# A change to a kernel

A Trainium2 kernel in raw Bass. Each change is traced through the code before it is run; then its result is given, and at the end why.

## The inputs

The reference program's inputs, by name, type and shape:

~~~text
x: float32 [3125, 128]
src: int32 [100000]
dst: int32 [100000]
edge_attr_64: float32 [100000, 64]
L0_gnn_W1a: float32 [128, 256]
L0_gnn_b1a: float32 [256]
L0_gnn_W2a: float32 [256, 256]
L0_gnn_b2a: float32 [256]
L0_gnn_W1b: float32 [256, 256]
L0_gnn_b1b: float32 [256]
L0_gnn_W2b: float32 [256, 128]
L0_gnn_b2b: float32 [128]
L1_gnn_W1: float32 [128, 256]
L1_gnn_att_l1: float32 [4, 64]
L1_gnn_att_r1: float32 [4, 64]
L1_gnn_b1: float32 [256]
L1_gnn_W2: float32 [256, 128]
L1_gnn_att_l2: float32 [4, 32]
L1_gnn_att_r2: float32 [4, 32]
L1_gnn_b2: float32 [128]
L2_gnn_gcn_w: float32 [4, 128, 128]
L2_gnn_gcn_b: float32 [4, 128]
L2_gnn_gru_w_ih: float32 [4, 384, 128]
L2_gnn_gru_w_hh: float32 [4, 384, 128]
L2_gnn_gru_b_ih: float32 [4, 384]
L2_gnn_gru_b_hh: float32 [4, 384]
L3_gnn_W1: float32 [64, 128]
L3_gnn_b1: float32 [128]
L3_gnn_W2: float32 [128, 128]
L3_gnn_b2: float32 [128]
L3_gnn_W3: float32 [128, 128]
L3_gnn_b3: float32 [128]
L3_gnn_W4: float32 [128, 128]
L3_gnn_b4: float32 [128]
~~~

## The kernel

This version passes the check below. Parts that the changes do not touch are left out, as marked.

~~~python
from contextlib import ExitStack
import concourse.bass as bass
from concourse import mybir
P = 128
N_NODES = 3125
NT = -(-N_NODES // P)
NP = NT * P
E = 100000
STEP = 2 * P
NC = -(-E // STEP) * 2
EP = NC * P
PAD_DST = 4095
NSTEP = NC // 2
LASTS = -(-NSTEP // P)
P_BITS = 7
WIN_BITS = 5
WIN = 1 << WIN_BITS
NWIN = NP // WIN
PER = P // WIN
KEYS = NT * WIN
KEYS_L = -(-NT // 2) * WIN
# ... lines 22 to 24 left out
GW = GT * P
HW = GW // 2
# ... lines 27 to 36 left out
ds = bass.ds
BIG = 1.0e30
ROUND = 8388608.0
def rows(ap, t, n=1):
    return ap[ds(t * P, n * P), :].rearrange("(n p) w -> p n w", p=P)
# ... lines 42 to 48 left out
    def sb(self, name, shape, dt=F32):
        return self.ctx.enter_context(self.nc.sbuf_tensor(name + self.tag, shape, dt))
    def ps(self, name, shape, dt=F32):
        return self.ctx.enter_context(self.nc.psum_tensor(name + self.tag, shape, dt))
    def sem(self, name):
        self.sems.append(self.nc.alloc_semaphore(name + self.tag))
        return self.sems[-1]
    def clear(self):
        if self.sems:
            self.nc.all_engine_barrier()
            self.nc.clear_and_free_semaphores(self.sems)
            self.nc.all_engine_barrier()
def make_constants(nc, K, D):
    with ExitStack() as ctx:
        m = Mem(nc, ctx)
        last = m.sb("a_last", [P, LASTS], I32)
        lastf = m.sb("a_lastf", [P, LASTS])
        edge = m.sb("a_edge", [P, NWIN + 1])
        over = m.sb("a_over", [P, LASTS, NWIN + 1], BF16)
        ones = m.sb("a_ones", [P, 1], BF16)
        row = m.sb("a_row", [1, NWIN + 1])
        wins = m.sb("a_wins", [1, NWIN + 1])
        far = m.sb("a_far", [P, FARS], I32)
        farf = m.sb("a_farf", [P, FARS])
        tile_edge = m.sb("a_tile_edge", [P, NT + 1])
        past = m.sb("a_past", [P, FARS, NT + 1], BF16)
        pcount = m.ps("a_pcount", [P, BANK])
        pstep = m.ps("a_pstep", [P, BANK])
        loaded, ready, counted, summed = (m.sem(f"a_{n}") for n in ("loaded", "ready", "counted", "summed"))
        with nc.Block() as block:
            @block.sync
            def _(sp):
                sp.dma_start(last[:, :], D["last_dst"]).then_inc(loaded, 16)
                sp.dma_start(far[:, :], D["far_dst"]).then_inc(loaded, 16)
            @block.gpsimd
            def _(pool):
                pool.iota(tile_edge[:, :], pattern=[[P, NT + 1]], base=0, channel_multiplier=0,
                          allow_small_or_imprecise_dtypes=True)
                pool.iota(edge[:, :], pattern=[[WIN, NWIN + 1]], base=0, channel_multiplier=0,
                          allow_small_or_imprecise_dtypes=True).then_inc(ready, 1)
                pool.iota(wins[:, :], pattern=[[1, NWIN + 1]], base=0, channel_multiplier=0,
                          allow_small_or_imprecise_dtypes=True).then_inc(ready, 1)
                pool.memset(K["identf"][:, :], 0.0).then_inc(ready, 1)
                pool.wait_ge(ready, 3)
                pool.affine_select(out=K["identf"][:, :], in_=K["identf"][:, :], compare_op=ALU.not_equal,
                                   fill=1.0, base=0, pattern=[[-1, P]], channel_multiplier=1).then_inc(ready, 1)
            @block.vector
            def _(dve):
                dve.memset(ones[:, :], 1.0)
                dve.wait_ge(loaded, 32)
                dve.tensor_copy(lastf[:, :], last[:, :])
                dve.tensor_copy(farf[:, :], far[:, :])
                dve.drain()
                dve.wait_ge(ready, 2)
                for k in range(LASTS):
                    dve.tensor_scalar(over[:, k, :], edge[:, :], lastf[:, k:k + 1], None, ALU.is_gt)
                for k in range(FARS):
                    dve.tensor_scalar(past[:, k, :], tile_edge[:, :], farf[:, k:k + 1], None, ALU.is_gt)
                dve.drain().then_inc(counted, 1)
                dve.wait_ge(ready, 4)
                dve.tensor_copy(K["identb"][:, :], K["identf"][:, :])
                dve.wait_ge(summed, 1)
                dve.tensor_tensor(row[:, :], pcount[0:1, 0:NWIN + 1], wins[:, :], ALU.add)
                dve.drain()
                dve.tensor_copy(K["bounds"][:, :], row[:, :])
                dve.tensor_copy(K["steps"][:, :], pstep[0:1, 0:NT + 1])
                dve.drain()
            @block.tensor
            def _(pe):
                pe.wait_ge(counted, 1)
                for k in range(LASTS):
                    mm = pe.matmul(pcount[0:1, 0:NWIN + 1], ones[:, :], over[:, k, :], start=(k == 0), stop=(k == LASTS - 1))
                for k in range(FARS):
                    mm = pe.matmul(pstep[0:1, 0:NT + 1], ones[:, :], past[:, k, :], start=(k == 0), stop=(k == FARS - 1))
                mm.then_inc(summed, 1)
def build_counts(nc, K, D, AT):
    with ExitStack() as ctx:
        m = Mem(nc, ctx)
        dst = m.sb("b_dst", [P, NC], I32)
        src = m.sb("b_src", [P, NC], I32)
        bits = m.sb("b_bits", [P, NC], I32)
        lof = m.sb("b_lof", [P, NC + 4 * NWIN])
        keyf = m.sb("b_keyf", [P, NC + 4 * NWIN])
# ... lines 132 to 139 stand in the diff
            m.sem(f"b_{n}") for n in ("loaded", "ready", "picked", "used", "closed", "moved", "diag"))
        halves = ((0, 0, KEYS_L), (1, KEYS_L, KEYS))
        real = slice(2 * NWIN, 2 * NWIN + NC)
        flat = AT[:, :, :].rearrange("p j d -> p (j d)")
        def bounds(eng, w):
            lo = eng.value_load(K["bounds"][0:1, ds(w, 1)], min_val=0, max_val=NSTEP + NWIN)
            hi = eng.value_load(K["bounds"][0:1, ds(w + 1, 1)], min_val=1, max_val=NSTEP + NWIN)
            return lo, hi
        with nc.Block() as block:
            @block.sync
            def _(sp):
                sp.dma_start(dst[:, :], D["dst_pc"]).then_inc(loaded, 16)
                sp.dma_start(src[:, :], D["src_pc"]).then_inc(loaded, 16)
            @block.gpsimd
            def _(pool):
                pool.iota(lanef[:, :], pattern=[[1, KEYS]], base=0, channel_multiplier=0,
                          allow_small_or_imprecise_dtypes=True).then_inc(ready, 1)
                pool.iota(base[:, :], pattern=[[KEYSPAN, NWIN]], base=0, channel_multiplier=0,
                          allow_small_or_imprecise_dtypes=True).then_inc(ready, 1)
                with pool.Fori(0, NT) as t:
                    pool.wait_ge(moved, t * (2 * PER) + 2 * PER + 2)
                    block_ = flat[:, ds(t * (NP + P), P)]
                    pool.tensor_tensor(block_, block_, K["identb"][:, :], ALU.add).then_inc(diag, 1)
                pool.wait_ge(diag, NT)
# ... lines 164 to 170 stand in the diff
                dve.tensor_scalar(bits[:, :], src[:, :], P - 1, None, ALU.bitwise_and)
                dve.drain()
                dve.tensor_copy(lof[:, real], bits[:, :])
                dve.drain()
                dve.tensor_scalar(bits[:, :], src[:, :], P_BITS, None, ALU.arith_shift_right)
                dve.drain()
                dve.tensor_scalar(keyf[:, real], bits[:, :], float(WIN), None, ALU.mult)
                dve.drain()
                dve.tensor_scalar(bits[:, :], dst[:, :], WIN - 1, None, ALU.bitwise_and)
                dve.drain()
                dve.tensor_tensor(keyf[:, real], keyf[:, real], bits[:, :], ALU.add)
                dve.drain()
                dve.tensor_scalar(bits[:, :], dst[:, :], WIN_BITS, None, ALU.arith_shift_right)
                dve.drain()
                dve.scalar_tensor_tensor(out=keyf[:, real], in0=bits[:, :], scalar=float(KEYSPAN), in1=keyf[:, real],
                                         op0=ALU.mult, op1=ALU.add)
                dve.drain().then_inc(ready, 1)
                with dve.Fori(0, NT) as t:
                    for q in range(PER):
# ... lines 190 to 200 stand in the diff
                act.sem_inc(moved, 2)
                with act.Fori(0, NT) as t:
                    for q in range(PER):
                        act.wait_ge(closed, t * PER + q + 1)
                        for h, lo, hi in halves:
                            act.activation(AT[:, lo // WIN:hi // WIN, ds(t * P + q * WIN, WIN)],
                                           acc[q % 2][:, h, 0:hi - lo].rearrange("p (j d) -> p j d", d=WIN),
                                           ACT.Copy).then_inc(moved, 1)
            @block.tensor
            def _(pe):
                pe.wait_ge(ready, 3)
                with pe.Fori(0, NT) as t:
                    for q in range(PER):
# ... lines 214 to 231 stand in the diff
    with ExitStack() as ctx:
        m = Mem(nc, ctx)
        NB = 2 if width <= P else 1
        stage = m.sb("s_stage", [P, NB, GT, width])
        loaded = [m.sem(f"s_loaded{b}") for b in range(NB)]
        hi, rest, mid, rest2, lo = (m.sem(f"s_{n}") for n in ("hi", "rest", "mid", "rest2", "lo"))
        with nc.Block() as block:
            @block.sync
            def _(sp):
                for g in range(NG):
                    if g >= NB:
                        sp.wait_ge(lo, g - NB + 1)
                    sp.dma_start(stage[:, g % NB, :, :], rows(source, g * GT, GT)).then_inc(loaded[g % NB], 16)
            @block.scalar
            def _(act):
                for g in range(NG):
                    part = [parts[:, k, g * GT:(g + 1) * GT, :] for k in range(SPLIT)]
                    if scale is None:
                        act.wait_ge(loaded[g % NB], 16 * (g // NB + 1))
                    else:
                        act.wait_ge(rest, 2 * g + 1)
                    act.activation(part[0], stage[:, g % NB, :, :], ACT.Copy).then_inc(hi, 1)
                    act.wait_ge(rest, 2 * g + 2)
                    act.activation(part[1], stage[:, g % NB, :, :], ACT.Copy).then_inc(mid, 1)
                    act.wait_ge(rest2, g + 1)
                    act.activation(part[2], stage[:, g % NB, :, :], ACT.Copy).then_inc(lo, 1)
            @block.vector
            def _(dve):
                for g in range(NG):
                    part = [parts[:, k, g * GT:(g + 1) * GT, :] for k in range(SPLIT)]
                    s = stage[:, g % NB, :, :]
                    if scale is not None:
                        dve.wait_ge(loaded[g % NB], 16 * (g // NB + 1))
                        dve.tensor_tensor(s, s, scale[:, g * GT:(g + 1) * GT].unsqueeze(2).broadcast_to([P, GT, width]),
                                          ALU.mult).then_inc(rest, 1)
                    else:
                        dve.sem_inc(rest, 1)
                    dve.wait_ge(hi, g + 1)
                    dve.tensor_tensor(s, s, part[0], ALU.subtract).then_inc(rest, 1)
                    dve.wait_ge(mid, g + 1)
                    dve.tensor_tensor(s, s, part[1], ALU.subtract).then_inc(rest2, 1)
def sum_neighbours(pe, AT, parts, banks, f, g, half):
    for j in range(NT):
        for k in range(SPLIT):
            mm = pe.matmul(banks, parts[:, k, j, f * P:(f + 1) * P], AT[:, j, ds(g * GW + half * HW, HW)],
                           start=(j == 0 and k == 0), stop=(j == NT - 1 and k == SPLIT - 1))
    return mm
def norm_stats(dve, y, stats, mv, n):
    for u in range(n):
        dve.bn_stats(stats[:, u, :], y[:, u, :])
    dve.drain()
    for u in range(n):
        dve.bn_aggr(mv[:, u, :], stats[:, u, :])
    dve.drain()
    dve.tensor_scalar(mv[:, 0:n, 1], mv[:, 0:n, 1], 1e-5, None, ALU.add)
    return dve.drain()
def norm_apply(dve, y, mv, n):
    dve.reciprocal(mv[:, 0:n, 1], mv[:, 0:n, 1])
    dve.drain()
    for u in range(n):
        dve.tensor_scalar(y[:, u, :], y[:, u, :], mv[:, u, 0:1], mv[:, u, 1:2], ALU.subtract, ALU.mult)
    return dve.drain()
def gin_conv(nc, K, D, AT, tag, source, fb, w1, b1, w2, b2, ow, target, residual, keep=None, outdeg=None):
    with ExitStack() as ctx:
        m = Mem(nc, ctx)
        parts = m.sb(f"{tag}_parts", [P, SPLIT, NT, fb * P], BF16)
        split_rows(nc, source, fb * P, parts)
        w1s = m.sb(f"{tag}_w1", [P, fb, 2 * P])
        w2s = m.sb(f"{tag}_w2", [P, 2, ow])
        b1s = m.sb(f"{tag}_b1", [P, 2])
        b2s = m.sb(f"{tag}_b2", [P, ow])
        hid = m.sb(f"{tag}_hid", [P, 2, GW])
        y = m.sb(f"{tag}_y", [P, GT, ow])
        stats = m.sb(f"{tag}_stats", [P, GT, 6])
        mv = m.sb(f"{tag}_mv", [P, GT, 2])
        pa = [m.ps(f"{tag}_pa{i}", [P, BANK]) for i in range(4)]
        pb = [m.ps(f"{tag}_pb{i}", [P, BANK]) for i in range(4)]
        weights, resid, summed, sums_out, hidden, hidden_out, made, taken, var, dev, done, stored, kept = (
            m.sem(f"{tag}_{n}") for n in ("weights", "resid", "summed", "sums_out", "hidden", "hidden_out", "made",
                                          "taken", "var", "dev", "done", "stored", "kept"))
        NS = 2 * fb
        with nc.Block() as block:
            @block.sync
            def _(sp):
# ... lines 316 to 323 left out
                with sp.Fori(0, NG) as g:
# ... lines 325 to 333 left out
            def _(pe):
                pe.wait_ge(weights, 64)
                with pe.Fori(0, NG) as g:
# ... lines 337 to 341 left out
                    for o in range(2):
                        for half in range(2):
                            for k in range(fb):
                                mm = pe.matmul(pb[2 * o + half][:, 0:HW], w1s[:, k, o * P:(o + 1) * P],
                                               hid[:, k, half * HW:(half + 1) * HW], start=(k == 0), stop=(k == fb - 1))
                    mm.then_inc(hidden, 1)
                    pe.wait_ge(hidden_out, 4 * (g + 1))
                    for u in range(GT):
                        if u == 4:
                            pe.wait_ge(taken, g * GT + 2)
                        for k in range(2):
                            mm = pe.matmul(pa[u % 4][:, 0:ow], hid[:, k, u * P:(u + 1) * P], w2s[:, k, :],
                                           start=(k == 0), stop=(k == 1))
                        mm.then_inc(made, 1)
            @block.scalar
            def _(act):
                act.wait_ge(weights, 64)
                with act.Fori(0, NG) as g:
# ... lines 360 to 368 left out
            def _(dve):
                dve.sem_inc(taken, 1)
                dve.wait_ge(weights, 64)
                with dve.Fori(0, NG) as g:
                    if outdeg is not None:
                        for u in range(GT):
                            dve.tensor_reduce(outdeg[:, ds(g * GT + u, 1)], AT[:, ds(g * GT + u, 1), :], AX_X, ALU.add)
# ... lines 376 to 397 left out
SC = 400
G = 4
# ... lines 400 to 402 left out
NPAIR = NBLK * BP
NROW = NBLK * ROWS
ECH = (NPAIR - NT + 1) * G
FARS = -(-ECH // G // P)
# ... lines 407 to 410 left out
def edge_tables(nc, K, D):
    with ExitStack() as ctx:
# ... lines 413 to 429 left out
        count = m.sb("p_count", [1, NPAIR])
# ... lines 431 to 440 left out
        with nc.Block() as block:
# ... lines 442 to 466 left out
            def _(pool):
                pool.iota(tiles[:, :], pattern=[[1, NT + 1]], base=0, channel_multiplier=0,
                          allow_small_or_imprecise_dtypes=True)
                pool.iota(count[:, :], pattern=[[1, NPAIR]], base=0, channel_multiplier=0,
# ... lines 471 to 475 left out
            def _(dve):
# ... lines 477 to 483 left out
                for t in range(1, NT):
                    dve.scalar_tensor_tensor(out=tile[:, :], in0=count[:, :], scalar=bound[0:1, t:t + 1], in1=tile[:, :],
# ... lines 486 to 489 left out
                for t in range(NT):
                    b = dve.value_load(boundi[0:1, t:t + 1], min_val=t, max_val=NPAIR - NT + t)
                    dve.tensor_scalar(rel[:, ds(b * G, NROW)], dst[:, ds((b - t) * G, NROW)], float(t * P), -1.0,
# ... lines 493 to 517 left out
            def _(act):
# ... lines 519 to 521 left out
                for t in range(NT):
                    b = act.value_load(boundi[0:1, t:t + 1], min_val=t, max_val=NPAIR - NT + t)
                    act.activation(near[:, ds(b * G, NROW)], src[:, ds((b - t) * G, NROW)], ACT.Copy)
# ... lines 525 to 531 left out
            def _(pe):
                pe.wait_ge(placed, 1)
                for i in range(2):
                    for q in range(4 * i, min(4 * i + 4, NQ)):
                        mm = pe.transpose(pt[i][:, q - 4 * i, :], rel[:, q * P:(q + 1) * P], K["identf"][:, :])
                    mm.then_inc(turned, 1)
# ... lines 538 to 540 left out
                for w in range(2):
                    mm = pe.transpose(pr[:, w, :], whole[:, w, :], K["identf"][:, :])
                mm.then_inc(back, 1)
def attention(nc, K, D, source, fin, w, att_l, att_r, bias, ch, target, elu):
    FB = fin // P
    wd = HEADS * ch
    RING = wd + 2 * HEADS
# ... lines 548 to 551 left out
    with ExitStack() as ctx:
# ... lines 553 to 555 left out
        acc = m.sb("t_acc", [P, NT, RING])
        biasb = m.sb("t_bias", [P, wd])
        with ExitStack() as ctx2:
# ... lines 559 to 573 left out
            weights, turned, xt_out, xw_made, xw_out, prods, sums, sig, own_in, hi, mid, lo, rest1, rest2, stored = (
                m2.sem(f"t_{n}") for n in ("weights", "turned", "xt_out", "xw_made", "xw_out", "prods", "sums", "sig",
                                           "own_in", "hi", "mid", "lo", "rest1", "rest2", "stored"))
            loaded = [m2.sem(f"t_loaded{b}") for b in range(2)]
            NX = GT * FB
            with nc.Block() as block:
# ... lines 580 to 595 left out
                def _(pe):
                    pe.wait_ge(weights, 64)
                    for g in range(NG):
# ... lines 599 to 605 left out
                        for u in range(GT):
                            if g * GT + u >= 2:
                                pe.wait_ge(xw_out, g * GT + u - 1)
                            for k in range(FB):
                                mm = pe.matmul(pxw[u % 2][:, 0:wd], xt[:, k, u * P:(u + 1) * P], ws[:, k, :],
                                               start=(k == 0), stop=(k == FB - 1))
                            mm.then_inc(xw_made, 1)
                @block.scalar
                def _(act):
                    act.wait_ge(weights, 64)
                    for g in range(NG):
# ... lines 617 to 631 left out
                        act.activation(parts[:, 0, span, :], line[:, b, :, 0:wd], ACT.Copy).then_inc(hi, 1)
# ... lines 633 to 635 left out
                        act.activation(parts[:, 2, span, :], rest[:, :, :], ACT.Copy).then_inc(lo, 1)
# ... lines 637 to 650 left out
                def _(dve):
                    dve.memset(acc[:, :, :], 0.0)
                    for g in range(NG):
                        span = slice(g * GT, (g + 1) * GT)
                        xw = line[:, g % 2, :, 0:wd]
                        dve.wait_ge(hi, g + 1)
                        if g:
                            dve.wait_ge(lo, g)
# ... lines 659 to 684 left out
                    dve.wait_ge(lo, NG)
                    dve.drain()
        with ExitStack() as ctx2:
            m2 = Mem(nc, ctx2)
            edge_passes(nc, K, D, m2, ch, xrows, parts, side, acc)
# ... lines 690 to 697 left out
        with nc.Block() as block:
# ... lines 699 to 717 left out
            def _(dve):
                own = acc[:, :, wd + HEADS:RING]
                dve.tensor_tensor(total[:, :, :], acc[:, :, wd:wd + HEADS], own, ALU.add)
                dve.drain()
                dve.tensor_scalar(alone[:, :, :], total[:, :, :], 0.0, None, ALU.is_equal)
# ... lines 723 to 730 left out
                for g in range(NG):
# ... lines 732 to 741 left out
                    dve.tensor_tensor(y[:, b, :, :], y[:, b, :, :], acc[:, span, 0:wd], ALU.add)
# ... lines 743 to 755 left out
def edge_passes(nc, K, D, m, ch, xrows, parts, side, acc):
    wd = HEADS * ch
    RING = wd + 2 * HEADS
# ... lines 759 to 763 left out
    HALF = ROWS // 2
# ... lines 765 to 774 left out
    lane = m.sb("e_lane", [P, 1])
# ... lines 776 to 789 left out
    before = m.sb("e_before", [1, P])
    after = m.sb("e_after", [1, P])
# ... lines 792 to 812 left out
    def steps(eng, step):
        step(-1, 1, -1, True, False, False, False)
        step(0, 0, 0, True, True, False, True)
        with eng.Fori(0, (NBLK - 4) // 2) as j:
# ... lines 817 to 832 left out
    with m.nc.Block() as block:
        @block.sync
        def _(sp):
            def load(k, s):
                if not isinstance(k, int):
                    sp.wait_ge(scored, k * NGRP - NGRP + 2)
                sp.dma_start(near[:, s, :], D["near"][:, ds(k * ROWS, ROWS)]).then_inc(near_in[s], 16)
                if not isinstance(k, int):
                    sp.wait_ge(picked, (k - 1) * (ROWS // DT))
                sp.dma_start(relb[:, s, :], D["place"].rearrange("(o r) e -> o (r e)", o=1)[
                    0:1, ds((k * ROWS + 1) * P, ROWS * P)].broadcast_to([P, ROWS * P])).then_inc(rows_in[s], 16)
                if not isinstance(k, int):
                    sp.wait_ge(owned, k - 1)
                for h in range(HEADS):
                    sp.dma_start(reset[h * ROWS:(h + 1) * ROWS, s, :], D["reset"][ds(k * ROWS, ROWS), :]).then_inc(block_in[s], 16)
                sp.dma_start(carry[0:1, s, :, :, :].rearrange("o w h r -> o (w h r)"), D["carry"][ds(k, 1), :]).then_inc(block_in[s], 16)
                sp.dma_start(starts[:, s, :], D["starts"][:, ds(k * ROWS, ROWS)]).then_inc(block_in[s], 16)
                sp.dma_start(mask[:, s, :], D["mask"][:, ds(k * ROWS, ROWS)]).then_inc(block_in[s], 16)
            load(0, 0)
            load(1, 1)
            with sp.Fori(0, NBLK // 2 - 1) as j:
# ... lines 854 to 856 left out
        def _(pool):
            pool.iota(lane[:, :], pattern=[[1, 1]], base=0, channel_multiplier=1,
# ... lines 859 to 871 left out
            with pool.Fori(0, NBLK // 2 - 1) as j:
# ... lines 873 to 875 left out
        def _(pe):
            def fetch(k, s, i, part, t):
                for x in range(XB):
# ... lines 879 to 886 left out
                    for n in range(SPLIT):
                        mm = pe.matmul(px[g % 2][:, x * wd:(x + 1) * wd], pick[:, 1 - s, r, :],
                                       parts[:, n, ds(t, 1), :].rearrange("p o c -> p (o c)"), start=(n == 0), stop=(n == SPLIT - 1))
                    if x == XB - 1:
                        mm.then_inc(summed, 1)
                    mm = pe.matmul(pside[r // HALF][:, r % HALF, :, :].rearrange("p n w -> p (n w)"), pick[:, 1 - s, r, :],
                                   side[:, ds(t, 1), :, :].rearrange("p o n w -> p (o n w)"), start=True, stop=True)
                    if r % HALF == HALF - 1:
                        mm.then_inc(side_out, 1)
# ... lines 896 to 914 left out
            def turn_pick(p, s, q):
                when(pe, pick_out, p)
                for c in range(G):
                    mm = pe.transpose(pturn[:, c, :], pick[:, s, q * G + c, :], K["identb"][:, :])
                mm.then_inc(pick_turned, 1)
            def apply(p, k, s, q):
# ... lines 921 to 924 left out
                for c in range(G):
                    mm = pe.matmul(psum[q % 2][:, 0:RING], whole_pick[:, q % 2, c, :], ring[:, s, q * G + c, :],
                                   start=(c == 0), stop=(c == G - 1))
                mm.then_inc(applied, 1)
            chain = {2: turn, 3: line_up, 4: stand_up, 5: turn_top, 8: spread_fade}
            def step(k, s, h, scores, maxima, prev, cur):
                for i in range(BP):
                    if scores:
                        t = pe.value_load(K["pair_tile"][0:1, ds((k + 1) * BP + i, 1)], min_val=0, max_val=NT - 1)
# ... lines 934 to 973 left out
        def _(dve):
            def pick_rows(k, s, u, uses):
# ... lines 976 to 978 left out
                dve.tensor_scalar(pick[:, s, u * DT:(u + 1) * DT, :],
                                  relb[:, s, u * DT * P:(u + 1) * DT * P].rearrange("p (r e) -> p r e", e=P),
                                  lane[:, 0:1], None, ALU.is_equal).then_inc(picked, 1)
# ... lines 982 to 1067 left out
            def add(p, k, s, q, t):
                into = acc[:, ds(t, 1), :]
# ... lines 1070 to 1083 left out
            def step(k, s, h, scores, maxima, prev, cur):
                if not scores and maxima:
                    dot(k, s, NGRP - 1)
                for i in range(BP):
                    now = summing(k, s, i, prev, cur)
                    if now:
                        t = dve.value_load(K["pair_tile"][0:1, ds(now[0], 1)], min_val=0, max_val=NT - 1)
# ... lines 1091 to 1160 left out
def gru_degrees(nc, K, AT, kept, outdeg, from_scale, to_scale):
    Q = NP // SC
    with ExitStack() as ctx:
# ... lines 1164 to 1168 left out
        with nc.Block() as block:
# ... lines 1170 to 1197 left out
            def _(pe):
                pe.wait_ge(ready, 1)
                for q in range(Q):
                    if q >= 2:
                        pe.wait_ge(moved, q - 1)
                    for j in range(NT):
                        mm = pe.matmul(psum[q % 2][:, 0:SC], ones[:, :], AT[:, j, q * SC:(q + 1) * SC],
                                       start=(j == 0), stop=(j == NT - 1))
                    mm.then_inc(made, 1)
def gru_block(nc, K, D, AT, b, source, from_scale, to_scale, parts, target, residual):
    split_rows(nc, source, P, parts, from_scale)
    with ExitStack() as ctx:
# ... lines 1210 to 1231 left out
        halves = [slice(i * HW, (i + 1) * HW) for i in range(2)]
        with nc.Block() as block:
            @block.sync
            def _(sp):
# ... lines 1236 to 1241 left out
                with sp.Fori(0, NG) as g:
# ... lines 1243 to 1249 left out
            def _(pe):
                pe.sem_inc(turned, 1)
                pe.wait_ge(weights, 80)
                with pe.Fori(0, NG) as g:
# ... lines 1254 to 1256 left out
                    for i in range(2):
                        pe.wait_ge(sums_out, g * 2 + i + 1)
                        pe.matmul(pg[2][i][:, 0:HW], wg[:, :], summed[:, halves[i]], start=True, stop=True).then_inc(convs, 1)
                    pe.wait_ge(convs_out, g * 2 + 2)
                    for c in range(GATES):
                        for i in range(2):
                            pe.matmul(pg[c][i][:, 0:HW], wi[:, c * P:(c + 1) * P], conv[:, halves[i]],
# ... lines 1264 to 1269 left out
            def _(act):
                act.wait_ge(biases, 1)
                with act.Fori(0, NG) as g:
                    for i in range(2):
                        act.wait_ge(convs, g * 2 + i + 1)
                        act.activation(conv[:, halves[i]], pg[2][i][:, 0:HW], ACT.Identity, bias=bg[:, 0:1]).then_inc(convs_out, 1)
                    for i in range(2):
                        act.wait_ge(gates, g * 6 + i + 1)
                        act.activation(reset[:, halves[i]], pg[0][i][:, 0:HW], ACT.Sigmoid, bias=brz[:, 0:1]).then_inc(gates_out, 1)
                    for i in range(2):
                        act.wait_ge(gates, g * 6 + 3 + i)
                        act.activation(keep[:, halves[i]], pg[1][i][:, 0:HW], ACT.Sigmoid, bias=brz[:, 1:2], scale=-1.0).then_inc(gates_out, 1)
# ... lines 1282 to 1287 left out
            def _(dve):
# ... lines 1289 to 1294 left out
                with dve.Fori(0, NG) as g:
                    for i in range(2):
                        dve.wait_ge(sums, g * 2 + i + 1)
                        dve.tensor_tensor(summed[:, halves[i]], pa[i][:, 0:HW], to_scale[:, ds(g * GW + i * HW, HW)],
# ... lines 1299 to 1301 left out
                    for i in range(2):
                        dve.wait_ge(gates_out, g * 4 + i + 1)
                        dve.wait_ge(gates, g * 6 + 5 + i)
                        dve.scalar_tensor_tensor(out=cand[:, halves[i]], in0=reset[:, halves[i]], scalar=bh[:, 2:3],
# ... lines 1306 to 1330 left out
SUB = 4
STEPS = -(-NC // SUB)
NCS = STEPS * SUB
def edge_messages(nc, K, D, source):
    with ExitStack() as ctx:
        m = Mem(nc, ctx)
        W = SUB * P
# ... lines 1338 to 1340 left out
        before = m.sb("e_before", [P, P])
        zeros = m.sb("e_zeros", [P, NT + 1, P])
# ... lines 1343 to 1369 left out
        def in_pairs(eng, step):
            with eng.Fori(0, (STEPS - 1) // 2) as j:
# ... lines 1372 to 1375 left out
        with nc.Block() as block:
            @block.sync
            def _(sp):
# ... lines 1379 to 1385 left out
                with sp.Fori(0, STEPS) as i:
                    slot, row = sp.snap(i % 2), sp.snap(i * W)
# ... lines 1388 to 1392 left out
                    sp.dma_start(rbft[:, :], D["edge_attr_t"][:, ds(row, W)]).then_inc(edges, 16)
                    sp.dma_start(src_row[:, ds(slot, 1), :].rearrange("p o e -> p (o e)"),
                                 D["src_row"][0:1, ds(row, W)].broadcast_to([P, W])).then_inc(edges, 16)
            @block.gpsimd
            def _(pool):
                pool.iota(dump[:, :], pattern=[[0, 1]], base=NP, channel_multiplier=1,
# ... lines 1399 to 1401 left out
                pool.affine_select(out=before[:, :], in_=before[:, :], compare_op=ALU.is_gt, fill=0.0, base=0,
                                   pattern=[[-1, P]], channel_multiplier=1).then_inc(ready, 1)
                pool.wait_ge(zeroed, 1)
                for u in range(SUB):
                    pool.dma_start(D["acc"][u].rearrange("(t p) f -> p t f", p=P), zeros[:, :, :]).then_inc(scattered[u], 16)
# ... lines 1407 to 1413 left out
                def scatter(i, s):
                    pool.wait_ge(targets, i + 1)
                    for u in range(SUB):
# ... lines 1417 to 1419 left out
                        pool.indirect_dma_start(out=D["acc"][u], in_=merged[:, u, :], in_offset=None, compute_op=ALU.add,
# ... lines 1421 to 1430 left out
            def _(pe):
# ... lines 1432 to 1439 left out
                def filter(i):
                    pe.wait_ge(hid_out, i + 2)
                    pe.wait_ge(filt_out, i + 1)
                    for u in range(SUB):
                        mm = pe.matmul(pw[:, u * P:(u + 1) * P], hid[:, u * P:(u + 1) * P], w2[:, :], start=True, stop=True)
                    mm.then_inc(filt, 1)
# ... lines 1446 to 1454 left out
                with pe.Fori(0, STEPS - 1) as i:
# ... lines 1456 to 1460 left out
            def _(act):
# ... lines 1462 to 1474 left out
                with act.Fori(0, STEPS - 1) as i:
# ... lines 1476 to 1479 left out
            def _(dve):
                dve.sem_inc(sames, 1)
                dve.sem_inc(filt_out, 1)
                dve.memset(zeros[:, :, :], 0.0).then_inc(zeroed, 1)
# ... lines 1484 to 1487 left out
                def near_of(i, s):
                    dve.tensor_copy(near[:, s, :], dst[:, ds(i * SUB, SUB)]).then_inc(nears, 1)
                near_of(0, 0)
                dve.wait_ge(ready, 3)
                def step(i, s, j):
                    dve.tensor_copy(srcf[:, :], src[:, ds(i * SUB, SUB)])
# ... lines 1494 to 1497 left out
                    for u in range(SUB):
                        dve.tensor_scalar(same[:, u * P:(u + 1) * P],
                                          src_row[:, ds(i % 2, 1), u * P:(u + 1) * P].rearrange("p o e -> p (o e)"),
                                          srcf[:, u:u + 1], None, ALU.is_equal)
# ... lines 1502 to 1523 left out
def node_update(nc, K, D, source, target):
    with ExitStack() as ctx:
# ... lines 1526 to 1542 left out
        with nc.Block() as block:
            @block.sync
            def _(sp):
# ... lines 1546 to 1550 left out
                with sp.Fori(0, NG) as g:
                    sp.wait_ge(stored, g * 16 + 16)
                    for u in range(SUB):
                        sp.dma_start(part[:, u, :, :], rows(D["acc"][u], g * GT, GT)).then_inc(loaded, 16)
# ... lines 1555 to 1561 left out
            def _(pe):
                pe.wait_ge(weights, 64)
                with pe.Fori(0, NG) as g:
                    pe.wait_ge(added, g + 1)
                    for u in range(GT):
                        mm = pe.transpose(pt[u // 4][:, u % 4 * P:(u % 4 + 1) * P], part[:, 0, u, :], K["identf"][:, :])
                    mm.then_inc(turned, 1)
# ... lines 1569 to 1572 left out
                    for u in range(GT):
                        mm = pe.matmul(po[u // 4][:, u % 4 * P:(u % 4 + 1) * P], hid[:, u * P:(u + 1) * P], w4[:, :],
                                       start=True, stop=True)
                    mm.then_inc(outs, 1)
            @block.scalar
            def _(act):
                act.wait_ge(weights, 64)
                with act.Fori(0, NG) as g:
# ... lines 1581 to 1586 left out
            def _(dve):
                dve.wait_ge(weights, 64)
                with dve.Fori(0, NG) as g:
# ... lines 1590 to 1610 left out
def gnn_program(nc, D):
# ... lines 1612 to 1631 left out
    D["acc"] = [nc.dram_tensor(f"acc{u}", [NP + P, P], F32, kind="Internal").ap() for u in range(SUB)]
    with ExitStack() as ctx:
        m = Mem(nc, ctx)
        K = dict(identf=m.sb("identf", [P, P]), identb=m.sb("identb", [P, P], BF16),
# ... lines 1636 to 1638 left out
        with ExitStack() as ctx2:
            AT = Mem(nc, ctx2).sb("gin_counts", [P, NT, NP], BF16)
# ... lines 1641 to 1652 left out
        with ExitStack() as ctx2:
            m2 = Mem(nc, ctx2)
            AT = m2.sb("gru_counts", [P, NT, NP], BF16)
# ... lines 1656 to 1665 left out
def laid_out(inputs):
# ... lines 1667 to 1674 left out
    def padded(v, n):
        full = np.zeros((n, v.shape[1]), v.dtype)
# ... lines 1677 to 1722 left out
~~~

## The check

Each version is built for the chip and then run in the instruction-level simulator with its race detector on. The run must end, and the outputs must be finite and agree with the reference within bounds. A version can fail by a data race, a semaphore race, a deadlock, NaN or inf, wrong values, a read of memory that it has not written, or a refusal by the build. The simulator fills memory that was never written with NaN and refuses most reads of bytes that still belong to an earlier tile. The race detector takes semaphore waits and drains, with what follows from them, as order. Queue order serves between TensorE's matmuls and transposes, except in the row-tile case below; on another engine it does not order a compute instruction's write after an earlier compute instruction's read, whatever the distance. It also counts as data races, when nothing orders them, two engines on one PSUM bank and 32-partition quadrant, reads included; two matmuls from different row tiles of one tiling mode into one bank and quadrant; and two Pool instructions in which different Q7 cores both read or both write the same 16 partitions, the cores being counted from each operand's start partition. A wait on an engine's compute instruction covers its earlier compute instructions. Most reads of SBUF or PSUM bytes last written under another tensor's name are refused, padding included.

## Change 1, to the kernel above

~~~diff
--- before.py
+++ after.py
@@ -132,8 +132,8 @@
         base = m.sb("b_base", [P, NWIN])
         lane = m.sb("b_lane", [P, KEYS], I16)
         lanef = m.sb("b_lanef", [P, KEYS])
-        pick_lo = m.sb("b_pick_lo", [P, 2, P], BF16)
-        pick_key = m.sb("b_pick_key", [P, 2, KEYS], BF16)
+        pick_lo = m.sb("b_pick_lo", [P, 4, P], BF16)
+        pick_key = m.sb("b_pick_key", [P, 4, KEYS], BF16)
         zeros = m.sb("b_zeros", [P, BANK], BF16)
         acc = [m.ps(f"b_acc{s}", [P, 2, BANK]) for s in range(2)]
         loaded, ready, picked, used, closed, moved, diag = (
@@ -164,7 +164,7 @@
             @block.vector
             def _(dve):
                 dve.memset(zeros[:, :], 0.0)
-                dve.drain().then_inc(used, 2)
+                dve.drain().then_inc(used, 4)
                 dve.wait_ge(ready, 2)
                 dve.tensor_copy(lane[:, :], lanef[:, :])
                 dve.wait_ge(loaded, 32)
@@ -190,11 +190,13 @@
                         w = dve.snap(t * PER + q)
                         lo, hi = bounds(dve, w)
                         with dve.Fori(lo, hi) as n:
+                            slot = dve.snap(n % 2)
                             for b in range(2):
                                 c = dve.snap((n - w + NWIN) * 2 + b)
                                 dve.wait_ge(used, n * 2 + b + 1)
-                                dve.tensor_scalar(pick_lo[:, b, :], lane[:, 0:P], lof[:, ds(c, 1)], None, ALU.is_equal)
-                                dve.tensor_scalar(pick_key[:, b, :], lane[:, :], base[:, ds(w, 1)], keyf[:, ds(c, 1)],
+                                dve.tensor_scalar(pick_lo[:, ds(slot * 2 + b, 1), :].rearrange("p o e -> p (o e)"), lane[:, 0:P],
+                                                  lof[:, ds(c, 1)], None, ALU.is_equal)
+                                dve.tensor_scalar(pick_key[:, ds(slot * 2 + b, 1), :].rearrange("p o e -> p (o e)"), lane[:, :], base[:, ds(w, 1)], keyf[:, ds(c, 1)],
                                                   ALU.add, ALU.is_equal).then_inc(picked, 1)
             @block.scalar
             def _(act):
@@ -214,18 +216,21 @@
                         w = pe.snap(t * PER + q)
                         lo, hi = bounds(pe, w)
                         pe.wait_ge(moved, w * 2)
-                        for h, a, z in halves:
-                            pe.matmul(acc[q % 2][:, h, 0:z - a], zeros[:, 0:P], zeros[:, 0:z - a],
-                                      start=True, stop=False, skip_group_check=True)
-                        with pe.Fori(lo, hi) as n:
+                        def count(n, first):
+                            slot = pe.snap(n % 2)
                             for b in range(2):
                                 pe.wait_ge(picked, n * 2 + b + 1)
                                 for h, a, z in halves:
-                                    mm = pe.matmul(acc[q % 2][:, h, 0:z - a], pick_lo[:, b, :], pick_key[:, b, a:z],
-                                                   start=False, stop=False, skip_group_check=True)
+                                    mm = pe.matmul(acc[q % 2][:, h, 0:z - a],
+                                                   pick_lo[:, ds(slot * 2 + b, 1), :].rearrange("p o e -> p (o e)"),
+                                                   pick_key[:, ds(slot * 2 + b, 1), a:z].rearrange("p o e -> p (o e)"),
+                                                   start=first and b == 0, stop=False, skip_group_check=True)
                                 mm.then_inc(used, 1)
+                        count(lo, True)
+                        with pe.Fori(lo + 1, hi) as n:
+                            count(n, False)
                         for h, a, z in halves:
-                            mm = pe.matmul(acc[q % 2][:, h, 0:z - a], zeros[:, 0:P], zeros[:, 0:z - a],
+                            mm = pe.matmul(acc[q % 2][:, h, 0:16], zeros[:, 0:P], zeros[:, 0:16],
                                            start=False, stop=True, skip_group_check=True)
                         mm.then_inc(closed, 1)
 def split_rows(nc, source, width, parts, scale=None):
~~~

### Trace

1. Hunks in order.
 - Hunk 1: `pick_lo` becomes `[P, 4, P]` and `pick_key` becomes `[P, 4, KEYS]`, both BF16 in SBUF.
 - Hunk 2: the initial credit on `used` becomes 4, on a DVE drain.
 - Hunk 3: the DVE writes slot `slot * 2 + b`, with `slot = dve.snap(n % 2)`, instead of slot `b`.
 - Hunk 4: on the PE, the opening zero matmuls go. `count(lo, True)` peels the first trip with `start=first and b == 0`. The loop runs from `lo + 1`. The closing zero matmuls cover only columns 0:16 of each half of `acc[q % 2]`.

2. Constants: NT = 25, NP = 3200, NC = 782, NSTEP = 391, NWIN = 100, PER = 4, KEYS = 800, KEYS_L = 416. `halves` gives widths 416 and 384. Growth per partition is 2·128·2 = 512 bytes plus 2·800·2 = 3200 bytes. The printed tensors sum to AT 160,000; dst, src and bits 9,384; lof and keyf 9,456; base 400; lane 1,600; lanef 3,200; picks 7,424; zeros 1,024. That makes 192,488 bytes, and `identf` with `identb` adds 768. The usable size is about 208 KiB, or 212,992 bytes. Some K entries are left out, so the sum is not complete, but about 19 KB stays free of what is printed.

3. How does n run? `bounds` is a step count plus `wins`, so bounds[w+1] ≥ bounds[w] + 1. Window w runs n from bounds[w] to bounds[w+1] − 1, and window w+1 begins where it ended. With nonnegative destinations, bounds[0] = 0. So i = 2n + b takes 0, 1, 2, ... without gaps, and the ring slot (n % 2)·2 + b equals i % 4 across window edges too.

4. Does the credit match four slots? The DVE does `dve.wait_ge(used, n * 2 + b + 1)`, a wait for i + 1. `used` starts at 4 and the PE adds one per chunk.
 - i = 0..3: waits of 1..4 are met by the DVE's own drain; slots 0..3 are first uses.
 - i = 4: a wait for 5 needs chunk 0 finished, and slot 0 is rewritten.
 - i = 401: a wait for 402 needs 398 chunks finished, the last being 397; slot 1 was last used by 397.
 - Last chunk: the same relation, i − 4 done.
 The increment sits on the last `halves` matmul of the chunk. PE matmuls complete in program order, so both halves have read their picks. The write-after-read is closed by that wait.

5. Can different increments meet one wait on `used`? The PE starts only after `pe.wait_ge(ready, 3)`. The third `ready` comes from a DVE drain issued after the drain carrying `used` += 4, so credit precedes every PE increment. The order is single.

6. PE reads: `pe.wait_ge(picked, n * 2 + b + 1)` for chunk i asks for i + 1 increments. Each is on the `pick_key` write, the second of the chunk, and a wait on it covers the `pick_lo` write before it. `pe.snap(n % 2)` gives the same slot from the same n. For the peeled call n = lo: lo = 5 makes slot 1, waits of 11 and 12, indices 2 and 3, exactly what the DVE writes at n = 5. The loop then continues at 6.

7. Is every chunk consumed once? `count(lo, True)` takes n = lo and the loop takes lo+1..hi−1. A window with at least one step is guaranteed by step 3, so the peel never consumes a chunk that the DVE does not write.

8. Zero-trip loop: windows 98 and 99 cover nodes 3136 to 3199, above 3125, and pads carry 4095, so both edges give the same count and hi = lo + 1. `pe.Fori(lo + 1, hi)` then has equal ends. As a range this is no trip, and the PE consumes exactly the one step. A loop body that ran anyway would wait on `picked` for ever after the last window; nothing printed says that the builder tests at the bottom, so that is not counted as a finding, only as a residual risk.

9. Accumulation without the opening zeros. At n = lo, b = 0 the matmul has `start=True` for h = 0 and h = 1. Each h is a separate row of `acc`, `[P, 2, BANK]`. The stationary operand has 128 columns, so all four quadrants are covered. The PSUM page of the Trainium skill says that such a matmul clears the bits over the bank and overwrites its output. Columns 0:416 and 0:384 are all written, the same columns that ACT reads. At b = 1 and later `first and b == 0` is False, and with bits set they add. The second `start` is in another bank, so it clears nothing of h = 0.

10. Does that overwrite still wait for ACT? `pe.wait_ge(moved, w * 2)` stands before `count(lo, True)`. `moved` begins at 2 and gains 2 per window: at w = 2 the wait for 4 needs window 0 moved, which used acc[0]; at w = 99 the wait for 198 needs windows 0..97. Closed.

11. Narrow closing matmul: columns 0:16 add zero onto written words; values do not change. `closed` increments on the h = 1 one, after all earlier matmuls in PE order, and ACT waits for `t * PER + q + 1`. Do columns 16 and up, never named by a `stop=True` matmul, matter? The same page measures the last flag as having no effect, and `skip_group_check=True` is on every matmul here. `zeros` is memset and drained before `ready` reaches 3, so both its slices hold 0.

12. Operand shapes. `pick_key[:, ds(...,1), a:z].rearrange("p o e -> p (o e)")` folds a size-1 dim over a partial row. `src_row[:, ds(i % 2, 1), u * P:(u + 1) * P].rearrange(...)` folds the same way in passing code. The results are [128,128], [128,416] and [128,384], each moving operand at most 512 columns. Partitions stay in dim 0. A register offset on the stationary operand is new among the printed lines; the Trainium skill does not say that it is barred, and the bf16 addresses are element-aligned.

13. DVE operands: outputs [P,128] and [P,800] match `lane[:, 0:P]` and `lane[:, :]`. Columns c = (n − w + 100)·2 + b run over 200..981, inside `real`, so no unwritten `lof` or `keyf` word is read. Every pick slot is written whole before its first read.

14. Could waits cycle? The DVE waits on PE chunk i − 4, the PE on DVE chunk i and on ACT window w − 2, and ACT on `closed` of its window. Each points backward. Pool's wait on `moved` is untouched.

15. Weighing: no printed line leaves an access unordered. The riskiest new access is the DVE rewriting slot i % 4 while the PE may still read it, closed by `dve.wait_ge(used, n * 2 + b + 1)` with credit 4. Small doubts remain over the empty loop and the dynamic stationary operand. The forecast is a pass.

Verdict before the run: it passes the check (chance of passing: 86 in 100).

### Result

The version deadlocked.

~~~text
DeadlockException: Deadlock detected!
simulate(): machine quiescent with 5 timeline(s) still parked — deadlock:
  The program has branches, so an instruction said to be still to come may never run.
  Core 0: PE is stuck at I-22993 (FusedRegOps, just before kernel.py:224): b_picked_4 (Sem102) is 980 and must be >= 981. Everything found on this core that adds to it has run; DVE I-573 (TensorScalarPtr, kernel.py:199) is the last in program order.
  Core 0: SP is stuck at I-1272 (EventSemaphore, just after kernel.py:152): barrier_Pool_Activation_PE_DVE_SP_release (Sem97) is 0 and must be >= 1. PL I-1275 (EventSemaphore) would add 4, but comes 7 instructions after I-22886, where PL is stuck; 71 more instructions would add to it.
  Core 0: DVE is stuck at I-1270 (EventSemaphore): barrier_Pool_Activation_PE_DVE_SP_release (Sem97) is 0 and must be >= 1. PL I-1275 (EventSemaphore) would add 4, but comes 7 instructions after I-22886, where PL is stuck; 71 more instructions would add to it.
  Core 0: PL is stuck at I-22886 (FusedRegOps, just before kernel.py:162): b_moved_4 (Sem105) is 200 and must be >= 202. ACT I-599 (Activation, kernel.py:208) adds 1 on each pass of its loop, and ACT is stuck in that loop at I-22931; 7 more instructions would add to it.
  Core 0: ACT is stuck at I-22931 (FusedRegOps, just before kernel.py:208): b_closed_4 (Sem104) is 99 and must be >= 100. PE I-819 (Matmult, kernel.py:233) adds 1 on each pass of its loop, and PE is stuck in that loop at I-22993; 3 more instructions would add to it.
~~~

## Trying a fix

PE needs `b_picked_4` at 981, and DVE has finished at 980. The last step ends in a pad, so the final bound is 390 + NWIN = 490 and DVE makes chunks 0 to 979. `n * 2 + b + 1` = 981 means n = 490, b = 0. `closed` at 99 puts PE in window 99, where lo = 489 and hi = 490. The peeled call asks for at most 980, so `pe.Fori(lo + 1, hi)` ran its body with equal ends. Step 8 weighed this but assumed no trip. Every one-step window also overruns, crediting `used` twice. One repair is exactly hi − lo trips with cleared written-bits beforehand. A 16-column zero matmul per bank with `start=True` gives both without a conditional; DVE's loop always has a trip.

~~~diff
--- before.py
+++ after.py
@@ -217,5 +217,8 @@
                         lo, hi = bounds(pe, w)
                         pe.wait_ge(moved, w * 2)
-                        def count(n, first):
+                        for h, a, z in halves:
+                            pe.matmul(acc[q % 2][:, h, 0:16], zeros[:, 0:P], zeros[:, 0:16],
+                                      start=True, stop=False, skip_group_check=True)
+                        with pe.Fori(lo, hi) as n:
                             slot = pe.snap(n % 2)
                             for b in range(2):
@@ -225,9 +228,6 @@
                                                    pick_lo[:, ds(slot * 2 + b, 1), :].rearrange("p o e -> p (o e)"),
                                                    pick_key[:, ds(slot * 2 + b, 1), a:z].rearrange("p o e -> p (o e)"),
-                                                   start=first and b == 0, stop=False, skip_group_check=True)
+                                                   start=False, stop=False, skip_group_check=True)
                                 mm.then_inc(used, 1)
-                        count(lo, True)
-                        with pe.Fori(lo + 1, hi) as n:
-                            count(n, False)
                         for h, a, z in halves:
                             mm = pe.matmul(acc[q % 2][:, h, 0:16], zeros[:, 0:P], zeros[:, 0:16],
~~~

PE now takes n = lo to hi − 1, exactly DVE's trips, and its last wait is 980. The narrow opener clears each bank's written-bits in all four quadrants. The first chunk then adds to zero in columns 0:16 and overwrites the rest up to 416 or 384; later chunks add. The four slots and narrow close remain. The new risk is a clear narrower than the bank, giving stale sums or NaN; the PSUM rules make that unlikely. Chance of passing: 87 in 100.

The patched version passed the check.

The run confirms that looping from `lo` to `hi` ends the deadlock and that a 16-column opener gives right values in the check; the patched version was not run on a chip. It cures the fault. It gives up the peel and the opener-free window, but keeps four slots and the narrow close. "Every one-step window also overruns, crediting `used` twice" is too wide: window 99's peeled call adds its two regular credits, and its extra trip parks before it adds any.

## Why change 1 failed

The rule is that this `Fori` enters its body without first testing for an empty range. It comes from the message's arithmetic and from the passing run of the patched version; the printed code only hints at it. Before the change the PE looped from `lo` to `hi`, where `wins` guarantees a trip. A chip running the failing program would be expected to hang as well: no increment ever brings `picked` to the awaited count. Not run there.

The trace in hindsight. Step 8 went wrong. It computed hi = lo + 1 for windows 98 and 99 and named the failure exactly: a body that ran anyway "would wait on `picked` for ever after the last window". It then let "As a range this is no trip" stand, taking Python's meaning for a device loop and filing the rest as residual risk.

The printed code hinted otherwise. `dve.tensor_tensor(row[:, :], pcount[0:1, 0:NWIN + 1], wins[:, :], ALU.add)` adds one step per window, so no window's loop from `lo` to `hi` is empty. The extra step also lets a step that straddles an edge be counted in both windows, so it is only weak evidence that an empty loop is unsafe.

Step 7's "never consumes a chunk that the DVE does not write" holds for the peel alone; the extra trip breaks it. Window 98's extra trip also takes n = 489, which window 99 then takes again, so not every chunk is consumed once. Step 4's "the PE adds one per chunk" fails for chunks 978 and 979, which are credited twice. Its relation survives that repeat, because its surplus increments of `used` follow the DVE's last pick. A one-step window earlier in the run would put the surplus before later picks and weaken the relation; whether the data has one is not printed.

Step 14's claim that each wait points backward is false: the PE's last wait points at a chunk that is never made. The steps on the waits at n = lo, on the written-bits and on the narrow close, 6, 9 and 11, hold.

To carry over. When a change peels the first trip off a run-time-bounded `Fori`, check whether the remaining range can be empty, and do not assume that an empty device loop is skipped; existing bounds that guarantee each loop one trip are a reason to ask.
